# Causal multi-head attention blocks alternated with windowed rotary attention and MLP layers

A Trainium2 kernel in raw Bass, and a series of changes to it. Each change is traced through the code, then its result is given.

The kernel alternates `causal` phases, which run causal attention over units in a two-stage pipeline, with `layers` phases, which run `DEPTH` layers of windowed rotary attention followed by an MLP. In `causal`, PE computes scores in a loop over four quads, DVE takes negated row maxima, ACT applies `Exp`, gpsimd copies values into `vq`, and PE accumulates outputs in PSUM banks 6 and 7. In the attention half of `layers`, each of eight 128-row tiles passes through projections, squares and norms, rotation, transposes, scores, softmax and output products, spread over PE, ACT, DVE and gpsimd. Explicit semaphores with running counts order the engines, and many are raised once by `START` beforehand, so their waits ask for a count plus `START`.

## The inputs

The reference program's inputs, by name, type and shape:

~~~text
L0_attn_a_x: float32 [2, 1024, 128]
L0_attn_a_Wq: float32 [3, 128, 128]
L0_attn_a_bq: float32 [3, 128]
L0_attn_a_Wk: float32 [3, 128, 128]
L0_attn_a_bk: float32 [3, 128]
L0_attn_a_Wv: float32 [3, 128, 128]
L0_attn_a_bv: float32 [3, 128]
L0_attn_a_Wo: float32 [3, 128, 128]
L0_attn_a_bo: float32 [3, 128]
L0_attn_a_ln_g: float32 [3, 128]
L0_attn_a_ln_b: float32 [3, 128]
L0_attn_a_Wout: float32 [128, 384]
L0_attn_a_bout: float32 [128]
L0_attn_a_ln2_g: float32 [128]
L0_attn_a_ln2_b: float32 [128]
L0_attn_b_Wqkv: float32 [128, 384]
L0_attn_b_Wout: float32 [128, 128]
L0_ffn_Wqkv: float32 [6, 128, 3072]
L0_ffn_q_scale: float32 [6, 64]
L0_ffn_k_scale: float32 [6, 64]
L0_ffn_Wo: float32 [6, 1024, 128]
L0_ffn_ln_g: float32 [6, 128]
L0_ffn_ln_b: float32 [6, 128]
L0_ffn_W1: float32 [6, 128, 682]
L0_ffn_b1: float32 [6, 682]
L0_ffn_W2: float32 [6, 341, 128]
L0_ffn_b2: float32 [6, 128]
~~~

## The kernel

This version passes the check below. Parts that the changes do not touch are left out, as marked.

~~~python
from contextlib import ExitStack
import numpy as np
import concourse.bass as bass
from concourse import mybir
F32 = mybir.dt.float32
BF16 = mybir.dt.bfloat16
ALU = mybir.AluOpType
ACT = mybir.ActivationFunctionType
AX = mybir.AxisListType
P = 128
BATCH, SEQ = 2, 1024
TOK = BATCH * SEQ
HEADS, HD = 16, 8
QT = SEQ // P
QUADS = HEADS // 4
SCALES = 3
DEPTH = 6
LH, LD = 16, 64
INNER = LH * LD
WIN = 32
HID = 341
HCH = [(0, 128), (128, 128), (256, 85)]
XW_COLS = WIN + 1 + SEQ
LN_EPS = 1e-5
CH = 512
NEG = -1e30
START = 1
COMBO_Q = [0, 0, 0, 1, 1, 2]
COMBO_K = [0, 1, 2, 0, 1, 0]
MROW = 8 * len(COMBO_Q)
AROW = MROW + 3
CROWS = 9
STEPS = [(c, kt, max(CH * c, P * kt), CH * (c + 1) - max(CH * c, P * kt))
         for c in range(2) for kt in range(4 * c + 4)]
NSTEP = len(STEPS)
# ... lines 36 to 53 left out
ORDER = quad_order()
PLAN = (("causal", "a"), ("layers", 0), ("causal", "b"), ("layers", 1))
def build(nc, t, out, scratch):
    with ExitStack() as ctx:
        def sb(name, shape, dt=F32, stack=ctx):
            return stack.enter_context(nc.sbuf_tensor(name, shape, dt))
        names = {}
        def sem(name):
            if name not in names:
                names[name] = ctx.enter_context(nc.semaphore(name))
            return names[name]
        ps = ctx.enter_context(nc.psum_tensor("ps", [P, 8, CH], F32))
# ... lines 66 to 100 left out
        LN = 8
        at = [0]
        with nc.Block() as block:
            @block.sync
            def _(sp):
                sp.dma_start(res[:], t["x"]).then_inc(const_in, 16)
                sp.dma_start(ident[:], t["ident"]).then_inc(const_in, 16)
                sp.dma_start(identb[:], t["identb"]).then_inc(const_in, 16)
                sp.wait_ge(const_in, 48)
            @block.gpsimd
            def _(pool):
                nc.gpsimd.memset(mean_w[:], 1.0 / P)
                nc.gpsimd.memset(eps_col[:], LN_EPS)
        def causal(kind):
            with ExitStack() as local:
# ... lines 116 to 147 left out
                den_eps = 1e-6 if kind == "a" else 0.0
                k = kind
                setup_in, w_in, part_out, stack_in = sem(k + "setup_in"), sem(k + "w_in"), sem(k + "part_out"), sem(k + "stack_in")
                s1_ready, s1_free = sem(k + "s1_ready"), sem(k + "s1_free")
                s2_ready, s2_free = sem(k + "s2_ready"), sem(k + "s2_free")
                pt_free = sem(k + "pt_free")
                ot_free = sem(k + "ot_free")
                vq_ready = sem(k + "vq_ready")
                with nc.Block() as block:
                    @block.sync
                    def _(sp):
                        sp.dma_start(mask_q[:], t["mask_q"]).then_inc(setup_in, 16)
                        sp.dma_start(mask_k[:], t["mask_k"]).then_inc(setup_in, 16)
                        sp.dma_start(sel[:], t["sel"]).then_inc(setup_in, 16)
                        n = 48
                        if kind == "a":
                            for i, name in enumerate(("bout", "ln2_g", "ln2_b")):
                                sp.dma_start(cols2[:, i:i + 1], t[name].rearrange("(p a) -> p a", a=1)).then_inc(setup_in, 16)
                                n += 16
                        sp.wait_ge(setup_in, n)
                    @block.gpsimd
                    def _(pool):
                        nc.gpsimd.memset(vq[:, :, :, :], 0.0).then_inc(vq_ready, 1)
                        nc.gpsimd.memset(wop[:, :, :], 0.0)
                        pool.wait_ge(vq_ready, 1)
                        nc.gpsimd.memset(vq[:, :, :, HD:HD + 1], 1.0)
                        for one in (s1_free, s2_free, pt_free, ot_free):
                            pool.sem_inc(one, START)
                        if kind == "b":
                            nc.gpsimd.memset(cols[:], 0.0)
                            nc.gpsimd.memset(bvb[:], 0.0)
                    @block.vector
                    def _(dve):
                        for i in range(2):
                            nc.vector.memzero(qs[i][:, :, :])
                            nc.vector.memzero(ks[i][:, :, :])
                        nc.vector.memset(nm[:], 0.0).then_inc(s1_free, 1)
                    @block.scalar
                    def _(act):
                        nc.scalar.activation(lnc[:, 0:1], eps_col[:], ACT.Copy).then_inc(s2_free, 1)
                    @block.tensor
                    def _(pe):
                        nc.tensor.matmul(ps[:, 0, 0:P], ident_b(), ident_b(), start=True, stop=True).then_inc(pt_free, 1)
                k0 = at[0]
                at[0] += 4 * LN
                with nc.Block() as block:
                    @block.tensor
                    def _(pe):
                        for c in range(4):
                            ln_pe(pe, k0 + LN * c, res[:, c * CH:(c + 1) * CH])
                    @block.scalar
                    def _(act):
                        for c in range(4):
                            ln_act(act, k0 + LN * c)
                    @block.vector
                    def _(dve):
                        for c in range(4):
                            sl = slice(c * CH, (c + 1) * CH)
                            ln_dve(dve, k0 + LN * c, res[:, sl], xl[:, sl])
                for i in range(len(units) + 1):
                    now = units[i] if i < len(units) else None
                    before = units[i - 1] if i else None
                    if now:
# ... lines 211 to 215 left out
                        with nc.Block() as block:
# ... lines 217 to 239 left out
                            def _(pe):
                                pe.wait_ge(w_in, nw * (i + 1))
                                for a in range(2):
                                    for c in range(2):
                                        last = nc.tensor.matmul(ps[:, 2 * a + c, :], wts[:, a, :],
                                                                xl[:, b * SEQ + c * CH:b * SEQ + (c + 1) * CH],
                                                                start=True, stop=True)
                                last.then_inc(step, 1)
                            @block.vector
                            def _(dve):
                                dve.wait_ge(step, k0 + 1)
                                for a in range(2):
# ... lines 252 to 254 left out
                                    k1 = k0 + 1 + 5 * a
                                    dve.drain().then_inc(step, 1)
                                    dve.wait_ge(step, k1 + 1)
                                    nc.vector.tensor_copy(parts[:, a, 0, :], qkf[a]).then_inc(step, 1)
# ... lines 259 to 268 left out
                    with nc.Block() as block:
                        @block.sync
                        def _(sp):
                            pass
                        @block.gpsimd
                        def _(pool):
                            if not before:
                                return
                            u = i - 1
                            with pool.Fori(0, QUADS) as quad:
                                pool.wait_ge(pt_free, NSTEP * (4 * u + quad) + 1 + START)
                                nc.gpsimd.tensor_copy(vq[:, :, :, 0:HD],
                                                      vrow[:, :, bass.ds(quad * 4 * HD, 4 * HD)].rearrange("p t (j d) -> p t j d", d=HD)
                                                      ).then_inc(vq_ready, 1)
                        @block.tensor
                        def _(pe):
                            with pe.Fori(0, QUADS) as quad:
# ... lines 286 to 290 left out
                                for what, x, y in ORDER:
                                    if what == "first":
# ... lines 293 to 296 left out
                                        lhs = qs[par1][:, bass.ds(quad * 4 + j, 1), qt * P:(qt + 1) * P]
                                        pe.wait_ge(s1_free, n1 + seen1 + START)
                                        cols_n = P * (qt + 1)
                                        last = None
# ... lines 301 to 313 left out
                                    elif what == "second":
                                        c, kt, q0, w = STEPS[x]
                                        j = y
                                        bank = 4 + seen2 % 2
                                        pe.wait_ge(s2_free, n2 + seen2 + START)
                                        diag = q0 == kt * P
                                        last = nc.tensor.matmul(ps[:, bank, 0:w], ks[par2][:, bass.ds(quad * 4 + j, 1), kt * P:(kt + 1) * P],
# ... lines 321 to 326 left out
                                    else:
                                        c, kt, q0, w = STEPS[x]
                                        if x == 0:
                                            pe.wait_ge(vq_ready, 4 * u + quad + 2)
                                        if kt == 0:
                                            pe.wait_ge(ot_free, 2 * (4 * u + quad) + c + START)
                                        pe.wait_ge(s2_free, n2 + 4 * x + 5 + START)
                                        for j in range(4):
                                            last = nc.tensor.matmul(ps[32 * j:32 * j + 32, 6 + c, q0 - c * CH:q0 - c * CH + w],
                                                                    vq[:, kt, j, :], pt[:, x % 2, j, 0:w],
                                                                    start=kt == 0, stop=kt == 4 * c + 3)
                                        last.then_inc(pt_free, 1)
                        @block.vector
                        def _(dve):
                            with dve.Fori(0, QUADS) as quad:
                                n1 = (4 * i + quad) * 4 * QT
                                u = i - 1
                                if now:
                                    seen1 = 0
                                    for what, x, y in ORDER:
# ... lines 347 to 350 left out
                                        dve.wait_ge(s1_ready, n1 + seen1 + 1)
                                        flat1 = ps[:, bank:bank + 2, :].rearrange("p a n -> p (a n)")
                                        nc.vector.tensor_reduce(nm[:, bass.ds(quad * 32 + j * QT + qt, 1)], flat1[:, 0:P * (qt + 1)],
                                                                AX.X, ALU.max, negate=True).then_inc(s1_free, 1)
                                        seen1 += 1
                                if before:
                                    dve.wait_ge(pt_free, NSTEP * (4 * u + quad + 1) + 1 + START)
                                    nc.vector.tensor_copy(ot[:, bass.ds(quad, 1), CH:2 * CH], ps[:, 7, :]).then_inc(ot_free, 1)
                        @block.scalar
                        def _(act):
                            if not before:
                                return
                            with act.Fori(0, QUADS) as quad:
# ... lines 364 to 367 left out
                                for x, (c, kt, q0, w) in enumerate(STEPS):
                                    act.wait_ge(pt_free, nst + x + START)
                                    for j in range(4):
                                        act.wait_ge(s2_ready, n2 + seen2 + 1)
                                        nc.scalar.activation(pt[:, x % 2, j, 0:w], ps[:, 4 + seen2 % 2, 0:w], ACT.Exp).then_inc(s2_free, 1)
                                        seen2 += 1
                                    if x == 4:
                                        act.wait_ge(pt_free, nst + 4 + 1 + START)
                                        nc.scalar.activation(ot[:, bass.ds(quad, 1), 0:CH], ps[:, 6, :], ACT.Copy).then_inc(ot_free, 1)
                    if now:
                        k0 = at[0]
                        at[0] += 6
                        s, b = now
                        with nc.Block() as block:
                            @block.tensor
                            def _(pe):
                                nc.tensor.transpose(ps[:, 0, 0:P], nm[:], ident[:]).then_inc(step, 1)
                            @block.vector
                            def _(dve):
                                dve.wait_ge(step, k0 + 1)
                                nc.vector.tensor_copy(mparts[:, 0, :], ps[:, 0, 0:P]).then_inc(step, 1)
                                dve.wait_ge(step, k0 + 2)
                                nc.vector.tensor_tensor(mrest[:], ps[:, 0, 0:P], mparts[:, 0, :], ALU.subtract).then_inc(step, 1)
                                dve.wait_ge(step, k0 + 3)
                                nc.vector.tensor_copy(mparts[:, 1, :], mrest[:]).then_inc(step, 1)
                                dve.wait_ge(step, k0 + 4)
                                nc.vector.tensor_tensor(mparts[:, 2, :], mrest[:], mparts[:, 1, :], ALU.subtract).then_inc(step, 1)
                                dve.wait_ge(step, k0 + 5)
                                dve.nop().then_inc(step, 1)
                            @block.sync
                            def _(sp):
                                sp.wait_ge(step, k0 + 6)
                                for c in range(3):
                                    sp.dma_start(qs[par1][MROW + c:MROW + c + 1, :, :].rearrange("p h (q n) -> p (h q) n", n=P),
                                                 mparts[:, c, :]).then_inc(sem(k + "m_in"), 16)
                                sp.wait_ge(sem(k + "m_in"), 48 * (i + 1))
                    if now:
                        k0 = at[0]
                        at[0] += 2
                        with nc.Block() as block:
                            @block.sync
                            def _(sp):
                                if kind == "a":
                                    sp.dma_start(bvb[:], t["bv"][s:s + 1, :].to_broadcast([P, P])).then_inc(sem(k + "bv_in"), 16)
                                    sp.wait_ge(sem(k + "bv_in"), 16 * (i + 1))
                            @block.tensor
                            def _(pe):
                                for kt in range(QT):
                                    last = nc.tensor.matmul(ps[:, 4 + kt // 4, (kt % 4) * P:(kt % 4 + 1) * P],
                                                            xl[:, b * SEQ + kt * P:b * SEQ + (kt + 1) * P], wts[:, 2, :],
                                                            start=True, stop=True)
                                last.then_inc(step, 1)
                            @block.vector
                            def _(dve):
                                if kind == "a":
                                    dve.wait_ge(sem(k + "bv_in"), 16 * (i + 1))
                                dve.wait_ge(step, k0 + 1)
                                nc.vector.tensor_tensor(vrow[:, :, :].rearrange("p t n -> p t n"),
                                                        ps[:, 4:6, :].rearrange("p a (t n) -> p (a t) n", n=P),
                                                        bvb[:].unsqueeze(1).to_broadcast([P, QT, P]), ALU.add).then_inc(step, 1)
                    if before:
                        s, b = before
                        nwo = 16 * (4 + (4 if kind == "a" else 0))
                        with nc.Block() as block:
                            @block.sync
                            def _(sp):
                                wo = t["WoT"][s] if kind == "a" else t["bWout"]
                                for j in range(4):
                                    sp.dma_start(wop[32 * j:32 * j + HD, :, :],
                                                 wo.rearrange("(q j d) o -> j d q o", j=4, d=HD)[j]).then_inc(sem(k + "wo_in"), 16)
                                if kind == "a":
                                    for n, name in enumerate(("bo", "ln_g", "ln_b")):
                                        sp.dma_start(cols[:, 2 + n:3 + n], t[name][s].rearrange("(p a) -> p a", a=1)).then_inc(sem(k + "wo_in"), 16)
                                    sp.dma_start(wout[:], t["WoutT"][s * P:(s + 1) * P, :]).then_inc(sem(k + "wo_in"), 16)
                                sp.wait_ge(sem(k + "wo_in"), nwo * i)
# ... lines 443 to 465 left out
                                def _(act):
                                    if kind == "a":
                                        ln_act(act, kln)
                                    if last_scale:
                                        ln_act(act, kln + LN + 3)
# ... lines 471 to 504 left out
        def layers(call):
            with ExitStack() as local:
# ... lines 507 to 554 left out
                A_IN = 80
# ... lines 556 to 564 left out
                M_IN = 12 * 16
                with nc.Block() as block:
                    @block.sync
                    def _(sp):
                        sp.dma_start(base[:, :, :, :], t["rot"]).then_inc(lin, 16)
                        sp.dma_start(lmask[:, :, :], t["lmask"]).then_inc(lin, 16)
                        load_attn(sp, 0)
                        sp.wait_ge(lin, 32)
                        sp.wait_ge(a_in, A_IN)
                    @block.vector
                    def _(dve):
                        nc.vector.memset(xa[:, :, :], 0.0)
                        nc.vector.memset(xb[:, :, :], 0.0)
                        nc.vector.memset(kt_[:, :, 0:WIN], 0.0)
                        nc.vector.memset(xw[:, :, :, :], 0.0)
                with nc.Block() as block:
                    @block.tensor
                    def _(pe):
                        for n in range(4):
                            ln_pe(pe, k0 + LN * n, res[:, n * CH:(n + 1) * CH])
                    @block.scalar
                    def _(act):
                        for n in range(4):
                            ln_act(act, k0 + LN * n)
                    @block.vector
                    def _(dve):
                        for n in range(4):
                            ln_dve(dve, k0 + LN * n, res[:, n * CH:(n + 1) * CH], xn[:])
                            o = WIN + (n % 2) * CH
                            nc.vector.tensor_copy(xa[0:64, n // 2, o:o + CH], xn[0:64, :])
                            nc.vector.tensor_copy(xa[64:P, n // 2, o + 1:o + 1 + CH], xn[64:P, :])
                            dve.drain()
                w_done = sem(c + "w_done")
                chain = sem(c + "mlp_step")
                S = {n: sem(c + n) for n in (
# ... lines 600 to 604 left out
                    def _(pool):
                        for one in (*S.values(), chain):
                            pool.sem_inc(one, START)
                with nc.Fori(0, DEPTH) as L:
                    with nc.Block() as block:
                        @block.sync
                        def _(sp):
                            load_mlp(sp, L)
                        @block.tensor
                        def _(pe):
                            pe.wait_ge(a_in, A_IN * (L + 1))
                            for h in range(LH):
                                e = 64 * (h % 2)
                                last = nc.tensor.matmul(ps[:, h // 4 * 2 + h % 2, (h % 4) // 2 * P:(h % 4) // 2 * P + P],
                                                        wvt[e:e + 64, h // 2, :], wo[e:e + 64, h // 2, :], start=True, stop=True)
                            last.then_inc(w_done, 1)
                        @block.scalar
                        def _(act):
                            act.wait_ge(w_done, L + 1)
                            for g in range(4):
                                nc.scalar.activation(mh[:, 4 * g:4 * g + 4, :].rearrange("p (r e) n -> p e r n", e=2),
                                                     ps[:, 2 * g:2 * g + 2, 0:2 * P].rearrange("p e (r n) -> p e r n", n=P), ACT.Copy)
                        @block.vector
                        def _(dve):
                            dve.wait_ge(a_in, A_IN * (L + 1))
                            for a in range(2):
                                full = sc[:, a, :].unsqueeze(1).to_broadcast([P, QT, LD])
                                nc.vector.tensor_tensor(tab[:, 2 * a, :, :], base[:, 2 * a, :, :], full, ALU.mult)
                                for lo, hi in ((0, 32), (32, 0)):
                                    part = sc[:, a, hi:hi + 32].unsqueeze(1).to_broadcast([P, QT, 32])
                                    nc.vector.tensor_tensor(tab[:, 2 * a + 1, :, lo:lo + 32], base[:, 2 * a + 1, :, lo:lo + 32], part, ALU.mult)
                    with nc.Fori(0, BATCH) as b:
                        with nc.Block() as block:
                            @block.vector
                            def _(dve):
                                nc.vector.tensor_copy(xs[:], xa[:, bass.ds(b, 1), :])
                        with nc.Block() as block:
                            n0 = (L * BATCH + b) * QT
                            @block.sync
                            def _(sp):
                                pass
                            @block.tensor
                            def _(pe):
                                def product(i, a):
                                    pe.wait_ge(S["qk_read"], 2 * (n0 + i) + a + START)
                                    for x in range(2):
                                        last = nc.tensor.matmul(ps[:, x, :], xs[:, WIN + i * P:WIN + (i + 1) * P],
                                                                wqk[:, a * INNER + x * CH:a * INNER + (x + 1) * CH], start=True, stop=True)
                                    last.then_inc(S["qk_ready"], 1)
                                def transposes(src, waits):
                                    for x in range(8):
                                        last = nc.tensor.transpose(ps[:, 2 + x // 4, (x % 4) * P:(x % 4 + 1) * P],
                                                                   src[:, x * P:(x + 1) * P], ident[:])
                                    last.then_inc(S["tr_ready"], 1)
                                product(0, 0)
                                product(0, 1)
                                for i in range(QT):
                                    n = n0 + i
                                    pe.wait_ge(S["unit_done"], 2 * n + 1 + START)
                                    pe.wait_ge(S["tr_read"], 3 * n + START)
                                    pe.wait_ge(S["g_read"], L * 4 + b * 2 + i // 4 + START)
                                    transposes(qkn[:, 0, :], None)
                                    if i + 1 < QT:
                                        product(i + 1, 0)
                                    pe.wait_ge(S["unit_done"], 2 * n + 2 + START)
                                    pe.wait_ge(S["tr_read"], 3 * n + 1 + START)
                                    transposes(qkn[:, 1, :], None)
                                    if i + 1 < QT:
                                        product(i + 1, 1)
                                    pe.wait_ge(S["s_read"], n + START)
                                    pe.wait_ge(S["tr_read"], 3 * n + 2 + START)
                                    for x in range(2):
                                        nc.tensor.matmul(ps[:, 4 + x, :], identb[:],
                                                         lmask[:, i, :].unsqueeze(1).to_broadcast([P, 8, 2 * WIN]),
                                                         start=True, stop=False, skip_group_check=True)
                                    for h in range(LH):
                                        e = 64 * (h % 2)
                                        for w in range(4):
                                            last = nc.tensor.matmul(
# ... lines 684 to 686 left out
                                                start=False, stop=True, skip_group_check=True)
                                    last.then_inc(S["s_ready"], 1)
                                    pe.wait_ge(S["y_read_a"], 2 * n + START)
                                    for w in range(2):
                                        o = i * P + 32 * w
                                        last = nc.tensor.transpose(ps[:, 6, w * P:(w + 1) * P], xs[:, o:o + P], ident[:])
                                    last.then_inc(S["xw_ready"], 1)
                                    pe.wait_ge(S["p_done"], n + 1 + START)
                                    transposes(pn[:, :, :].rearrange("p h j -> p (h j)"), None)
                                    pe.wait_ge(S["xw_done"], n + 1 + START)
                                    pe.wait_ge(S["tr_read"], 3 * n + 3 + START)
                                    for half in range(2):
                                        pe.wait_ge(S["y_read_v"], 2 * n + half + START)
                                        pe.wait_ge(S["y_read_a"], 2 * n + half + START)
                                        for w in range(2):
                                            for e in range(2):
                                                ww = 2 * half + w
                                                last = nc.tensor.matmul(ps[:, 6 + e, w * 256:(w + 1) * 256], xw[:, ww, e, :],
                                                                        ptl[:, :, 32 * ww:32 * ww + 32], start=True, stop=True)
                                        last.then_inc(S["y_ready"], 1)
                                    if i % 4 == 3:
                                        pe.wait_ge(S["y_read_v"], 2 * n + 2 + START)
                                        pe.wait_ge(S["y_read_a"], 2 * n + 2 + START)
                                        for h in range(LH):
                                            last = nc.tensor.matmul(ps[:, 2, :], mh[:, h, :], yb[:, h, :], start=h == 0, stop=h == LH - 1)
                                        last.then_inc(S["g_ready"], 1)
                            @block.scalar
                            def _(act):
                                def squares(i, a):
                                    act.wait_ge(S["qk_ready"], 2 * (n0 + i) + a + 1 + START)
                                    act.wait_ge(S["ss_done"], 2 * (n0 + i) + START)
                                    nc.scalar.activation(sq[:, a, :].rearrange("p (x n) -> p x n", x=2), ps[:, 0:2, :], ACT.Square).then_inc(S["sq_done"], 1)
                                def norms(i):
                                    act.wait_ge(S["ss_done"], 2 * (n0 + i) + 2 + START)
                                    act.wait_ge(S["rn_done"], n0 + i + START)
                                    nc.scalar.activation(ss[:, :, :], ss[:, :, :], ACT.Sqrt).then_inc(S["sd_done"], 1)
                                squares(0, 0)
                                squares(0, 1)
                                norms(0)
                                for i in range(QT):
                                    n = n0 + i
                                    act.wait_ge(S["tr_ready"], 3 * n + 1 + START)
                                    act.wait_ge(S["s_ready"], n + START)
                                    nc.scalar.activation(qt_[:, :, :].rearrange("p (x g) n -> p x (g n)", x=2), ps[:, 2:4, :], ACT.Copy).then_inc(S["tr_read"], 1)
                                    if i + 1 < QT:
                                        squares(i + 1, 0)
                                    act.wait_ge(S["tr_ready"], 3 * n + 2 + START)
                                    for x in range(2):
                                        ins = nc.scalar.activation(kt_[:, 4 * x:4 * x + 4, WIN + i * P:WIN + (i + 1) * P],
                                                                   ps[:, 2 + x, :].rearrange("p (g n) -> p g n", n=P), ACT.Copy)
                                    ins.then_inc(S["tr_read"], 1)
                                    if i + 1 < QT:
                                        squares(i + 1, 1)
                                        norms(i + 1)
                                    act.wait_ge(S["xw_ready"], n + 1 + START)
                                    act.wait_ge(S["y_ready"], 2 * n + START)
                                    for r in range(2):
                                        src = ps[64 * r:64 * r + 64, 6, 0:2 * P].rearrange("p (w n) -> p w n", n=P)
                                        for e in range(2):
                                            ins = nc.scalar.activation(xw[64 * e:64 * e + 64, 2 * r:2 * r + 2, e, :], src, ACT.Copy)
                                    ins.then_inc(S["xw_done"], 1)
                                    act.wait_ge(S["s_read"], n + 1 + START)
                                    nc.scalar.activation(pe_[:, :, :], pd[:, :, :], ACT.Exp, scale=8.0).then_inc(S["exp_done"], 1)
                                    act.wait_ge(S["tr_ready"], 3 * n + 3 + START)
                                    nc.scalar.activation(ptl[:, :, :].rearrange("p (x g) n -> p x (g n)", x=2), ps[:, 2:4, :], ACT.Copy).then_inc(S["tr_read"], 1)
                                    for half in range(2):
                                        act.wait_ge(S["y_ready"], 2 * n + half + 1 + START)
                                        act.wait_ge(S["g_ready"], L * 4 + b * 2 + i // 4 + START)
                                        o = (i % 4) * P + half * 64
                                        for w in range(2):
                                            ins = nc.scalar.activation(
                                                yb[:, :, o + 32 * w:o + 32 * w + 32].rearrange("p (g e) n -> p e g n", e=2)[:, 0],
                                                ps[:, 6, w * 256:(w + 1) * 256].rearrange("p (g n) -> p g n", n=WIN), ACT.Copy)
                                        ins.then_inc(S["y_read_a"], 1)
                            @block.gpsimd
                            def _(pool):
                                for i in range(QT):
                                    for a in range(2):
                                        m = 2 * (n0 + i) + a
                                        pool.wait_ge(S["cos_sin_done"], m + 1 + START)
                                        nc.gpsimd.tensor_tensor(rc[:, a, :], rc[:, a, :], rs[:, a, :], ALU.add).then_inc(S["rot_done"], 1)
                                        pool.wait_ge(S["rot_done"], m + 1 + START)
                                        pool.wait_ge(S["rn_done"], n0 + i + 1 + START)
                                        nc.gpsimd.tensor_tensor(qkn[:, a, :].rearrange("p (h d) -> p h d", d=LD),
                                                                rc[:, a, :].rearrange("p (h d) -> p h d", d=LD),
                                                                rn[:, a, :].unsqueeze(2).to_broadcast([P, LH, LD]), ALU.mult).then_inc(S["unit_done"], 1)
                            @block.vector
                            def _(dve):
                                def rotate(i, a):
                                    m = 2 * (n0 + i) + a
                                    dve.wait_ge(S["sq_done"], m + 1 + START)
                                    dve.wait_ge(S["tr_ready"], (3 * (n0 + i) - (2 - a) if i else 3 * n0) + START)
                                    src = ps[:, 0:2, :].rearrange("p x (h d) -> p (x h) d", d=LD)
                                    dst = rc[:, a, :].rearrange("p (h d) -> p h d", d=LD)
                                    dsin = rs[:, a, :].rearrange("p (h d) -> p h d", d=LD)
                                    nc.vector.tensor_tensor(dst, src, tab[:, 2 * a, i, :].unsqueeze(1).to_broadcast([P, LH, LD]), ALU.mult)
                                    for lo, hi in ((0, 32), (32, 0)):
                                        ins = nc.vector.tensor_tensor(dsin[:, :, lo:lo + 32], src[:, :, hi:hi + 32],
                                                                      tab[:, 2 * a + 1, i, lo:lo + 32].unsqueeze(1).to_broadcast([P, LH, 32]), ALU.mult)
                                    ins.then_inc(S["qk_read"], 1)
                                    dve.wait_ge(S["qk_read"], m + 1 + START)
                                    nc.vector.tensor_reduce(ss[:, a, :], sq[:, a, :].rearrange("p (h d) -> p h d", d=LD), AX.X, ALU.add).then_inc(S["ss_done"], 1)
                                    dve.sem_inc(S["cos_sin_done"], 1)
                                def norms(i):
                                    dve.wait_ge(S["sd_done"], n0 + i + 1 + START)
                                    dve.wait_ge(S["unit_done"], 2 * (n0 + i) + START)
                                    nc.vector.tensor_scalar(rn[:, :, :], ss[:, :, :], 1e-12, None, ALU.max).then_inc(S["rmax_done"], 1)
                                    dve.wait_ge(S["rmax_done"], n0 + i + 1 + START)
                                    nc.vector.reciprocal(rn[:, :, :], rn[:, :, :]).then_inc(S["rn_done"], 1)
                                rotate(0, 0)
                                rotate(0, 1)
                                norms(0)
                                for i in range(QT):
                                    n = n0 + i
                                    if i + 1 < QT:
                                        rotate(i + 1, 0)
                                        rotate(i + 1, 1)
                                        norms(i + 1)
                                    dve.wait_ge(S["s_ready"], n + 1 + START)
                                    sc_ps = ps[:, 4:6, :].rearrange("p e (g j) -> p e g j", j=2 * WIN)
                                    mxv = mx[:].rearrange("p (e g) -> p e g", e=2)
                                    nc.vector.tensor_reduce(mxv, sc_ps, AX.X, ALU.max).then_inc(S["mx_done"], 1)
                                    dve.wait_ge(S["mx_done"], n + 1 + START)
                                    dve.wait_ge(S["tr_ready"], 3 * n + START)
                                    nc.vector.tensor_tensor(pd[:, :, :].rearrange("p (g e) j -> p e g j", e=2), sc_ps,
                                                            mxv.unsqueeze(3).to_broadcast([P, 2, LH // 2, 2 * WIN]), ALU.subtract).then_inc(S["s_read"], 1)
                                    dve.wait_ge(S["exp_done"], n + 1 + START)
                                    nc.vector.tensor_reduce(lsum[:], pe_[:, :, :], AX.X, ALU.add).then_inc(S["sum_done"], 1)
                                    dve.wait_ge(S["sum_done"], n + 1 + START)
                                    nc.vector.reciprocal(rl[:], lsum[:]).then_inc(S["rl_done"], 1)
                                    dve.wait_ge(S["rl_done"], n + 1 + START)
                                    nc.vector.tensor_tensor(pn[:, :, :], pe_[:, :, :], rl[:].unsqueeze(2).to_broadcast([P, LH, 2 * WIN]), ALU.mult).then_inc(S["p_done"], 1)
                                    for half in range(2):
                                        dve.wait_ge(S["y_ready"], 2 * n + half + 1 + START)
                                        dve.wait_ge(S["g_ready"], L * 4 + b * 2 + i // 4 + START)
                                        o = (i % 4) * P + half * 64
                                        for w in range(2):
                                            ins = nc.vector.tensor_copy(
                                                yb[:, :, o + 32 * w:o + 32 * w + 32].rearrange("p (g e) n -> p e g n", e=2)[:, 1],
                                                ps[:, 7, w * 256:(w + 1) * 256].rearrange("p (g n) -> p g n", n=WIN))
                                        ins.then_inc(S["y_read_v"], 1)
                                    if i % 4 == 3:
                                        dve.wait_ge(S["g_ready"], L * 4 + b * 2 + i // 4 + 1 + START)
                                        o = WIN + (i // 4) * CH
                                        nc.vector.tensor_tensor(xb[0:64, bass.ds(b, 1), o:o + CH], ps[0:64, 2, :], xs[0:64, o:o + CH], ALU.add)
                                        nc.vector.tensor_tensor(xb[64:P, bass.ds(b, 1), o + 1:o + 1 + CH], ps[64:P, 2, :], xs[64:P, o + 1:o + 1 + CH], ALU.add).then_inc(S["g_read"], 1)
                    with nc.Block() as block:
                        @block.sync
                        def _(sp):
                            load_attn(sp, L + 1)
                    MS = 16
                    with nc.Fori(0, BATCH) as b:
                        with nc.Block() as block:
# ... lines 840 to 843 left out
                            def _(pe):
                                pe.wait_ge(m_in, M_IN * (L + 1))
                                for cc in range(2):
# ... lines 847 to 858 left out
                                    for g, (h0, w) in enumerate(HCH):
                                        last = nc.tensor.matmul(ps[:, 0, :], w2[0:w, g, :], hh[0:w, g, :], start=g == 0, stop=g == 2)
                                    last.then_inc(sem(c + "w2_done"), 1)
                            @block.scalar
                            def _(act):
# ... lines 864 to 874 left out
                            def _(dve):
                                dve.wait_ge(m_in, M_IN * (L + 1))
                                for cc in range(2):
# ... lines 878 to 888 left out
                                    for g, (h0, w) in enumerate(HCH):
                                        nc.vector.scalar_tensor_tensor(hh[0:w, g, :], ps[0:w, 2 + g, :], b1[0:w, 0, g:g + 1], gl[0:w, g, :], ALU.add, ALU.mult).then_inc(chain, 1)
                                    dve.wait_ge(sem(c + "w2_done"), L * 4 + b * 2 + cc + 1)
                                    nc.vector.scalar_tensor_tensor(xa[0:64, bass.ds(b, 1), o:o + CH], ps[0:64, 0, :], gcols[0:64, 2:3], xb[0:64, bass.ds(b, 1), o:o + CH], ALU.add, ALU.add)
                                    nc.vector.scalar_tensor_tensor(xa[64:P, bass.ds(b, 1), o + 1:o + 1 + CH], ps[64:P, 0, :], gcols[64:P, 2:3], xb[64:P, bass.ds(b, 1), o + 1:o + 1 + CH], ALU.add, ALU.add).then_inc(chain, 1)
                with nc.Block() as block:
                    @block.sync
                    def _(sp):
                        sp.wait_ge(a_in, A_IN * (DEPTH + 1))
                    @block.vector
                    def _(dve):
                        r = res[:, :].rearrange("p (b n) -> p b n", b=BATCH)
                        nc.vector.tensor_tensor(r[0:64], r[0:64], xa[0:64, :, WIN:WIN + SEQ], ALU.add)
                        nc.vector.tensor_tensor(r[64:P], r[64:P], xa[64:P, :, WIN + 1:WIN + 1 + SEQ], ALU.add)
# ... lines 903 to 906 left out
            def _(sp):
                sp.dma_start(out, res[:]).then_inc(out_done, 16)
                sp.wait_ge(out_done, 16)
# ... lines 910 to 960 left out
    def tr(a):
        return np.ascontiguousarray(np.swapaxes(a, -1, -2))
    def wrap(a):
        return np.concatenate([a, a[:1]])
# ... lines 965 to 977 left out
def kernel(**inputs):
# ... lines 979 to 982 left out
    t = {k[3:]: nc.dram_tensor(k, v.shape, mybir.dt.from_np(v.dtype), kind="ExternalInput").ap() for k, v in data.items()}
    out = nc.dram_tensor("out", (P, TOK), F32, kind="ExternalOutput").ap()
    scratch = nc.dram_tensor("scratch", (2, 3, P, SEQ), BF16, kind="Internal").ap()
# ... lines 986 to 990 left out
~~~

## The check

Each version is built for the chip and then run in the instruction-level simulator with its race detector on. The run must end, and the outputs must be finite and agree with the reference within bounds. A version can fail by a data race (a PSUM bank conflict among them), a semaphore race, a deadlock, NaN or inf, wrong values, a read of memory that it has not written, or a refusal by the build. The simulator fills memory that was never written with NaN and refuses most reads of bytes that still belong to an earlier tile.

## Change 1, to the kernel above

~~~diff
--- before.py
+++ after.py
@@ -151,8 +151,8 @@
                 s1_ready, s1_free = sem(k + "s1_ready"), sem(k + "s1_free")
                 s2_ready, s2_free = sem(k + "s2_ready"), sem(k + "s2_free")
                 pt_free = sem(k + "pt_free")
-                ot_free = sem(k + "ot_free")
-                vq_ready = sem(k + "vq_ready")
+                ot_ready, ot_free = sem(k + "ot_ready"), sem(k + "ot_free")
+                vq_ready, vq_free = sem(k + "vq_ready"), sem(k + "vq_free")
                 with nc.Block() as block:
                     @block.sync
                     def _(sp):
@@ -171,7 +171,7 @@
                         nc.gpsimd.memset(wop[:, :, :], 0.0)
                         pool.wait_ge(vq_ready, 1)
                         nc.gpsimd.memset(vq[:, :, :, HD:HD + 1], 1.0)
-                        for one in (s1_free, s2_free, pt_free, ot_free):
+                        for one in (s1_free, s2_free, pt_free, ot_free, vq_free):
                             pool.sem_inc(one, START)
                         if kind == "b":
                             nc.gpsimd.memset(cols[:], 0.0)
@@ -276,7 +276,7 @@
                                 return
                             u = i - 1
                             with pool.Fori(0, QUADS) as quad:
-                                pool.wait_ge(pt_free, NSTEP * (4 * u + quad) + 1 + START)
+                                pool.wait_ge(vq_free, 4 * u + quad + START)
                                 nc.gpsimd.tensor_copy(vq[:, :, :, 0:HD],
                                                       vrow[:, :, bass.ds(quad * 4 * HD, 4 * HD)].rearrange("p t (j d) -> p t j d", d=HD)
                                                       ).then_inc(vq_ready, 1)
@@ -336,6 +336,10 @@
                                                                     vq[:, kt, j, :], pt[:, x % 2, j, 0:w],
                                                                     start=kt == 0, stop=kt == 4 * c + 3)
                                         last.then_inc(pt_free, 1)
+                                        if kt == 4 * c + 3:
+                                            pe.drain().then_inc(ot_ready, 1)
+                                            if c == 1:
+                                                pe.drain().then_inc(vq_free, 1)
                         @block.vector
                         def _(dve):
                             with dve.Fori(0, QUADS) as quad:
@@ -354,7 +358,7 @@
                                                                 AX.X, ALU.max, negate=True).then_inc(s1_free, 1)
                                         seen1 += 1
                                 if before:
-                                    dve.wait_ge(pt_free, NSTEP * (4 * u + quad + 1) + 1 + START)
+                                    dve.wait_ge(ot_ready, 2 * (4 * u + quad) + 2)
                                     nc.vector.tensor_copy(ot[:, bass.ds(quad, 1), CH:2 * CH], ps[:, 7, :]).then_inc(ot_free, 1)
                         @block.scalar
                         def _(act):
@@ -372,7 +376,7 @@
                                         nc.scalar.activation(pt[:, x % 2, j, 0:w], ps[:, 4 + seen2 % 2, 0:w], ACT.Exp).then_inc(s2_free, 1)
                                         seen2 += 1
                                     if x == 4:
-                                        act.wait_ge(pt_free, nst + 4 + 1 + START)
+                                        act.wait_ge(ot_ready, 2 * (4 * u + quad) + 1)
                                         nc.scalar.activation(ot[:, bass.ds(quad, 1), 0:CH], ps[:, 6, :], ACT.Copy).then_inc(ot_free, 1)
                     if now:
                         k0 = at[0]
@@ -714,7 +718,7 @@
                             def _(act):
                                 def squares(i, a):
                                     act.wait_ge(S["qk_ready"], 2 * (n0 + i) + a + 1 + START)
-                                    act.wait_ge(S["ss_done"], 2 * (n0 + i) + START)
+                                    act.wait_ge(S["ss_done"], 2 * (n0 + i) + (0 if a == 0 else 0) + START)
                                     nc.scalar.activation(sq[:, a, :].rearrange("p (x n) -> p x n", x=2), ps[:, 0:2, :], ACT.Square).then_inc(S["sq_done"], 1)
                                 def norms(i):
                                     act.wait_ge(S["ss_done"], 2 * (n0 + i) + 2 + START)
@@ -775,7 +779,7 @@
                                 def rotate(i, a):
                                     m = 2 * (n0 + i) + a
                                     dve.wait_ge(S["sq_done"], m + 1 + START)
-                                    dve.wait_ge(S["tr_ready"], (3 * (n0 + i) - (2 - a) if i else 3 * n0) + START)
+                                    dve.wait_ge(S["tr_ready"], 3 * (n0 + i) - (2 - a) if i else 3 * n0 + START)
                                     src = ps[:, 0:2, :].rearrange("p x (h d) -> p (x h) d", d=LD)
                                     dst = rc[:, a, :].rearrange("p (h d) -> p h d", d=LD)
                                     dsin = rs[:, a, :].rearrange("p (h d) -> p h d", d=LD)
~~~

The change adds semaphores `ot_ready` and `vq_free`, raised by PE drains and replacing `pt_free` in three waits, leaves the `squares` count numerically equal, and drops `START` from `rotate`'s `tr_ready` wait when `i` is nonzero. Two things are to be checked: whether `rotate` overwrites `rc` and `rs` only after gpsimd has finished with them, and whether `ot_ready` and `vq_free` counts match their waits in every quad.

gpsimd reads slot `a` of `rs` in the add, waits for `rot_done`, reads `rc` in the multiply and raises `unit_done`. For nonzero `i`, `rotate`'s `tr_ready` count is one transpose group short of the group behind that multiply. `rotate` also waits for `sq_done`, raised by `squares(i, a)`. ACT issues `squares(i, 0)` after the previous tile's first `tr_ready` wait and `squares(i, 1)` after its second. PE issues those transposes after `unit_done` for a = 0 and a = 1. The Trainium skill's "PSUM — Partial Sum Buffer" makes ACT's queue strict FIFO, so the slot is free.

`STEPS` has 4 entries for c = 0 and 8 for c = 1. `kt == 4 * c + 3` holds at x = 3 and x = 11, so a quad raises `ot_ready` twice and `vq_free` once. `ot_ready` starts at 0; ACT asks for `2 * (4 * u + quad) + 1`, DVE for `+ 2`. `vq_free` starts at START; gpsimd asks for `4 * u + quad + START`, every earlier quad. By the same page a drain waits for an idle engine, so each increment follows its matmuls.

Verdict: it passes the check.

Result: the version passed the check.

## Change 2, on top of change 1

~~~diff
--- before.py
+++ after.py
@@ -695,13 +695,13 @@
                                         o = i * P + 32 * w
                                         last = nc.tensor.transpose(ps[:, 6, w * P:(w + 1) * P], xs[:, o:o + P], ident[:])
                                     last.then_inc(S["xw_ready"], 1)
-                                    pe.wait_ge(S["p_done"], n + 1 + START)
+                                    pe.wait_ge(S["p_done"], n + 1)
                                     transposes(pn[:, :, :].rearrange("p h j -> p (h j)"), None)
-                                    pe.wait_ge(S["xw_done"], n + 1 + START)
-                                    pe.wait_ge(S["tr_read"], 3 * n + 3 + START)
+                                    pe.wait_ge(S["xw_done"], n + 1)
+                                    pe.wait_ge(S["tr_read"], 3 * n + 3)
                                     for half in range(2):
-                                        pe.wait_ge(S["y_read_v"], 2 * n + half + START)
-                                        pe.wait_ge(S["y_read_a"], 2 * n + half + START)
+                                        pe.wait_ge(S["y_read_v"], 2 * n + half)
+                                        pe.wait_ge(S["y_read_a"], 2 * n + half)
                                         for w in range(2):
                                             for e in range(2):
                                                 ww = 2 * half + w
@@ -709,28 +709,28 @@
                                                                         ptl[:, :, 32 * ww:32 * ww + 32], start=True, stop=True)
                                         last.then_inc(S["y_ready"], 1)
                                     if i % 4 == 3:
-                                        pe.wait_ge(S["y_read_v"], 2 * n + 2 + START)
-                                        pe.wait_ge(S["y_read_a"], 2 * n + 2 + START)
+                                        pe.wait_ge(S["y_read_v"], 2 * n + 2)
+                                        pe.wait_ge(S["y_read_a"], 2 * n + 2)
                                         for h in range(LH):
                                             last = nc.tensor.matmul(ps[:, 2, :], mh[:, h, :], yb[:, h, :], start=h == 0, stop=h == LH - 1)
                                         last.then_inc(S["g_ready"], 1)
                             @block.scalar
                             def _(act):
                                 def squares(i, a):
-                                    act.wait_ge(S["qk_ready"], 2 * (n0 + i) + a + 1 + START)
-                                    act.wait_ge(S["ss_done"], 2 * (n0 + i) + (0 if a == 0 else 0) + START)
+                                    act.wait_ge(S["qk_ready"], 2 * (n0 + i) + a + 1)
+                                    act.wait_ge(S["ss_done"], 2 * (n0 + i) + (0 if a == 0 else 0))
                                     nc.scalar.activation(sq[:, a, :].rearrange("p (x n) -> p x n", x=2), ps[:, 0:2, :], ACT.Square).then_inc(S["sq_done"], 1)
                                 def norms(i):
-                                    act.wait_ge(S["ss_done"], 2 * (n0 + i) + 2 + START)
-                                    act.wait_ge(S["rn_done"], n0 + i + START)
+                                    act.wait_ge(S["ss_done"], 2 * (n0 + i) + 2)
+                                    act.wait_ge(S["rn_done"], n0 + i)
                                     nc.scalar.activation(ss[:, :, :], ss[:, :, :], ACT.Sqrt).then_inc(S["sd_done"], 1)
                                 squares(0, 0)
                                 squares(0, 1)
                                 norms(0)
                                 for i in range(QT):
                                     n = n0 + i
-                                    act.wait_ge(S["tr_ready"], 3 * n + 1 + START)
-                                    act.wait_ge(S["s_ready"], n + START)
+                                    act.wait_ge(S["tr_ready"], 3 * n + 1)
+                                    act.wait_ge(S["s_ready"], n)
                                     nc.scalar.activation(qt_[:, :, :].rearrange("p (x g) n -> p x (g n)", x=2), ps[:, 2:4, :], ACT.Copy).then_inc(S["tr_read"], 1)
                                     if i + 1 < QT:
                                         squares(i + 1, 0)
~~~

The change removes `START` from later tensor engine waits in the tile loop and from the scalar engine's waits in `squares`, `norms` and before the `qt_` copy. Two things are to be checked: whether the `p_done` wait holds the transposes of `pn` until the vector engine has written that tile, and whether the `qk_ready` wait holds `squares` until its `product` has filled `ps[:, 0:2, :]`.

DVE's multiply writes `pn` and raises `p_done` once per tile. START has put the semaphore at 1, so after n multiplies its value is n + 1, which is all that the wait for `n + 1` asks. The transposes can thus read `pn` before the current tile's multiply. PE reaches them only after `product(0, 0)`, `product(0, 1)`, both `qkn` transposes and the score matmuls.

At L = 0, b = 0, `product(0, 0)` waits for `qk_read` 0 + 0 + START, which is met. It writes `ps[:, 0, :]` and `ps[:, 1, :]` and raises `qk_ready` on the second matmul. `squares(0, 0)` now asks `qk_ready` for 0 + 0 + 1 = 1, which START alone supplies, and `ss_done` for 0. ACT reads `ps[:, 0:2, :]` at block entry while PE fills the same two banks, with nothing between them. The Trainium skill's "PSUM — Partial Sum Buffer" states that two engines on one bank and quadrant collide and that the reader mostly gets wrong data. This is PE's first work in the block, so it is met before the `pn` transposes.

Verdict: it fails with a data race.

Result: the version failed with a data race.

~~~text
PsumBankConflict: PSUM bank conflict (core 0): Activation READ(ps) and the earlier PE WRITE(ps) both use PSUM bank 0, partitions 0-31, and nothing orders them: the earlier instruction is PE instruction #5244 and engine Activation is only synchronized with PE instructions through #5243. Two engines may not access one 2048-byte PSUM bank within the same 32-partition quadrant at the same time, reads included and whether or not their bytes overlap (here partitions 0-127 on PE and 0-127 on Activation): the bank is one single-ported RAM per partition and the hardware does not arbitrate. On trn2 the NEFF runs to completion and NRT reports TRAINIUM_NC_ERROR_TYPE_PSUM_COLLISION (NRT_EXEC_COMPLETED_WITH_ERR, code 1004), a colliding read can return corrupted data and a colliding Activation or DVE write is mostly dropped; measured for every pairing of a PE write, an Activation read or write and a DVE read or write in one block, clean across quadrants and across banks. Order the two with a semaphore wait, or put them on different banks. (neuron-cc's scheduler fences such pairs, in a pass concourse does not run; Tile serializes the accesses to each PSUM bank.)
[cut]
~~~

## Change 3, to the kernel above

~~~diff
--- before.py
+++ after.py
@@ -714,7 +714,7 @@
                             def _(act):
                                 def squares(i, a):
                                     act.wait_ge(S["qk_ready"], 2 * (n0 + i) + a + 1 + START)
-                                    act.wait_ge(S["ss_done"], 2 * (n0 + i) + START)
+                                    act.wait_ge(S["ss_done"], 2 * (n0 + i) + (0 if a == 0 else 0) + START)
                                     nc.scalar.activation(sq[:, a, :].rearrange("p (x n) -> p x n", x=2), ps[:, 0:2, :], ACT.Square).then_inc(S["sq_done"], 1)
                                 def norms(i):
                                     act.wait_ge(S["ss_done"], 2 * (n0 + i) + 2 + START)
@@ -775,7 +775,7 @@
                                 def rotate(i, a):
                                     m = 2 * (n0 + i) + a
                                     dve.wait_ge(S["sq_done"], m + 1 + START)
-                                    dve.wait_ge(S["tr_ready"], (3 * (n0 + i) - (2 - a) if i else 3 * n0) + START)
+                                    dve.wait_ge(S["tr_ready"], 3 * (n0 + i) - (2 - a) if i else 3 * n0 + START)
                                     src = ps[:, 0:2, :].rearrange("p x (h d) -> p (x h) d", d=LD)
                                     dst = rc[:, a, :].rearrange("p (h d) -> p h d", d=LD)
                                     dsin = rs[:, a, :].rearrange("p (h d) -> p h d", d=LD)
~~~

The change adds a term that is always zero to the `ss_done` count in `squares` and drops `START` from `rotate`'s `tr_ready` count when `i` is nonzero. Two things are to be checked: whether `rotate`'s remaining waits keep it from overwriting `rc` and `rs` while gpsimd still uses them, and whether `squares` overwrites `sq` only after the preceding tile's `tensor_reduce` has read it.

gpsimd uses slot `a` of `rc` and `rs` in the add and then, behind `rot_done`, in the multiply that raises `unit_done`. For nonzero `i`, `rotate`'s `tr_ready` wait proves one transpose group too few. Its `sq_done` wait for `m + 1 + START` needs `squares(i, a)` complete. ACT issues `squares(i, 0)` behind the previous tile's wait for the `qkn[:, 0, :]` transposes, and `squares(i, 1)` behind the wait for those of `qkn[:, 1, :]`. PE issues these behind `unit_done` for a = 0 and a = 1. ACT's queue is strict FIFO by the Trainium skill's "PSUM — Partial Sum Buffer", so gpsimd has left slot `a`. For `i` = 0 the count `3 * n0 + START` is unchanged and covers all earlier tiles.

`squares(i, a)` overwrites `sq[:, a, :]`, and the `tensor_reduce` reading that slot raises `ss_done`, two increments per tile. The new count is still `2 * (n0 + i) + START` for both `a`. With START taken off, it demands 2(n0 + i) reductions, which are both of every preceding tile: at n0 = 0, i = 1, the two of tile 0. Each slot has been read before it is rewritten.

Verdict: it passes the check.

Result: the version passed the check.
